# A change to a kernel

A Trainium2 kernel in Tile for eight cores. Each change is traced through the code before it is run; then its result is given, and at the end why.

## The inputs

From the reference program:

~~~python
kernel_name = 'mk_seq_postln_d1_jaxref_r8_83b021'
~~~

The reference program's inputs, by name, type and shape, before any split over the cores:

~~~text
L0_attn_embeddings: bfloat16 [8, 512, 128]
L0_attn_W_Q: bfloat16 [128, 128]
L0_attn_W_K: bfloat16 [128, 128]
L0_attn_W_V: bfloat16 [128, 128]
L0_ffn_gate_w: bfloat16 [128, 8]
L0_ffn_gate_b: bfloat16 [8]
L0_ffn_w1: bfloat16 [8, 128, 512]
L0_ffn_b1: bfloat16 [8, 512]
L0_ffn_w2: bfloat16 [8, 512, 128]
L0_ffn_b2: bfloat16 [8, 128]
L0_ffn_ln_g: bfloat16 [128]
L0_ffn_ln_b: bfloat16 [128]
~~~

## The kernel

This version passes the check below.

~~~python
import concourse.bass as bass
import concourse.tile as tile
from concourse import mybir
from concourse.libnrt import (
    PhysicalAddress,
    get_dma_mask_from_physical,
    logical_to_physical_core_id,
)
F32 = mybir.dt.float32
BF16 = mybir.dt.bfloat16
ALU = mybir.AluOpType
ACT = mybir.ActivationFunctionType
AX = mybir.AxisListType
ET = mybir.EngineType
NEG = -1.0e30
EPS = 1e-5
TEMP = 0.9
def input_shard_spec():
    return {"L0_attn_embeddings": (("core_a", "core_b", "hbm"), None, None)}
def _bcast(ap, parts):
    a = ap.unsqueeze(0)
    return a.broadcast_to([parts, *a.shape[1:]])
def kernel(tc, ins, outs):
    nc = tc.nc
    V, S, T, G = nc.vector, nc.scalar, nc.tensor, nc.gpsimd
    emb = ins["L0_attn_embeddings"]
    out = outs[0]
    scale = 1.0 / float(128.0) ** 0.5
    with (
        tc.sbuf_pool(name="const", bufs=1) as cp,
        tc.sbuf_pool(name="work", bufs=4) as wk,
        tc.sbuf_pool(name="hid", bufs=6) as hp,
        tc.psum_pool(name="ps", bufs=1) as ps,
    ):
        uid = [0]
        def bank(n):
            uid[0] += 1
            return ps.tile([128, 512], F32, name=f"b{uid[0]}", offset=2048 * n)
        def bankh(n):
            uid[0] += 1
            return ps.tile([128, 1024], BF16, name=f"b{uid[0]}", offset=2048 * n)
        def big(n):
            uid[0] += 1
            return ps.tile([128, 2, 512], F32, name=f"b{uid[0]}", offset=4096 * n)
        x_sb = cp.tile([128, 4, 128], BF16, name="x_sb")
        wq = cp.tile([128, 128], BF16, name="wq")
        wk_ = cp.tile([128, 128], BF16, name="wk")
        wva = cp.tile([128, 144], BF16, name="wva")
        gw = cp.tile([128, 8], BF16, name="gw")
        gb = cp.tile([128, 8], BF16, name="gb")
        w1 = cp.tile([128, 8, 512], BF16, name="w1")
        w1p = cp.tile([128, 8, 512], BF16, name="w1p")
        w2 = cp.tile([128, 8, 4, 128], BF16, name="w2")
        b2 = cp.tile([16, 2, 128], BF16, name="b2")
        lng = cp.tile([128, 128], BF16, name="lng")
        lnb = cp.tile([128, 128], BF16, name="lnb")
        w1d = ins["L0_ffn_w1"]
        w2d = ins["L0_ffn_w2"]
        def load_w1(es):
            nc.sync.dma_start(out=w1[:, es], in_=w1d[es].rearrange("e d f -> d e f"))
        def load_w2(es):
            nc.sync.dma_start(out=w2[:, es], in_=w2d[es].rearrange("e (p q) d -> p e q d", q=4))
        V.memset(b2[:], 0.0)
        nc.sync.dma_start(out=x_sb[:], in_=emb[0].rearrange("(c p) d -> p c d", p=128))
        nc.sync.dma_start(out=wq[:], in_=ins["L0_attn_W_Q"][:, :])
        nc.sync.dma_start(out=wk_[:], in_=ins["L0_attn_W_K"][:, :])
        nc.sync.dma_start(out=wva[:, 0:128], in_=ins["L0_attn_W_V"][:, :])
        nc.sync.dma_start(out=gw[:], in_=ins["L0_ffn_gate_w"][:, :])
        load_w1(slice(0, 1))
        row = cp.tile([128, 7, 512], BF16, name="row")
        def load_row(es):
            nc.sync.dma_start(out=row[:, es.start - 1:es.stop - 1], in_=_bcast(w1d[es, 127, :], 128))
        for es in (slice(1, 3), slice(3, 6)):
            load_row(es)
            load_w1(es)
            if es.start == 1:
                nc.sync.dma_start(out=gb[:], in_=_bcast(ins["L0_ffn_gate_b"][:], 128))
        load_w1(slice(6, 8))
        nc.sync.dma_start(out=w1p[127:128].rearrange("o e f -> o (e f)"),
                          in_=ins["L0_ffn_b1"][:, :].rearrange("e f -> (e f)").unsqueeze(0))
        load_w2(slice(0, 2))
        load_row(slice(6, 8))
        load_w2(slice(2, 4))
        load_w2(slice(4, 8))
        for k in range(2):
            nc.sync.dma_start(out=b2[8 * k:8 * k + 8, k], in_=ins["L0_ffn_b2"][:, :])
        nc.sync.dma_start(out=lnb[:], in_=_bcast(ins["L0_ffn_ln_b"][:], 128))
        nc.sync.dma_start(out=lng[:], in_=_bcast(ins["L0_ffn_ln_g"][:], 128))
        gath = [cp.tile([128, 7, 128], BF16, name=f"gath{c}") for c in range(4)]
        groups = [list(range(8))]
        with (
            tc.collective(replica_groups=groups, shared_outs=[g[:] for g in gath], sems=4) as cc,
            tc.manual_schedule(engines={ET.PE, ET.Activation, ET.DVE, ET.Pool}),
        ):
            recv = cc.sems
            negones = cp.tile([128, 128], BF16, name="negones")
            V.memset(negones[:], -1.0)
            ident = cp.tile([128, 128], BF16, name="ident")
            V.memset(ident[:], 0.0)
            dummy = cp.tile([128, 1], F32, name="dummy")
            V.memset(dummy[:], 0.0)
            S.activation(dummy[:], dummy[:], ACT.Exp)
            G.affine_select(out=ident[:], in_=ident[:], compare_op=ALU.not_equal, fill=1.0,
                            base=0, pattern=[[-1, 128]], channel_multiplier=1)
            wide = negones[:].unsqueeze(1).broadcast_to([128, 2, 128])
            wt = bank(7)
            def warm(k):
                for _ in range(k):
                    T.matmul(wt[:, 0:256].rearrange("p (a b) -> p a b", b=128), negones[:], wide)
            warm(10)
            maskq = cp.tile([128, 128], BF16, name="maskq")
            V.memset(maskq[:], 0.0)
            G.affine_select(out=maskq[:], in_=maskq[:], compare_op=ALU.is_ge, fill=NEG,
                            base=0, pattern=[[-1, 128]], channel_multiplier=1)
            maskk = cp.tile([128, 128], BF16, name="maskk")
            V.memset(maskk[:], 0.0)
            G.affine_select(out=maskk[:], in_=maskk[:], compare_op=ALU.is_ge, fill=NEG,
                            base=0, pattern=[[1, 128]], channel_multiplier=-1)
            a0 = cp.tile([128, 128], BF16, name="a0")
            G.affine_select(out=a0[:], in_=ident[:], compare_op=ALU.not_equal, fill=-1.0,
                            base=-127, pattern=[[0, 128]], channel_multiplier=1)
            ones = cp.tile([128, 128], BF16, name="ones")
            V.memset(ones[:], 1.0)
            mhalf = cp.tile([128, 1], F32, name="mhalf")
            V.memset(mhalf[:], -0.5)
            va = cp.tile([128, 4, 137], BF16, name="va")
            V.memset(va[:, :, 136:137], 1.0)
            x1b = cp.tile([128, 4, 128], BF16, name="x1b")
            V.memset(x1b[:, :, 127:128], 1.0)
            tieb = cp.tile([128, 8], F32, name="tieb")
            for e in range(8):
                V.memset(tieb[:, e:e + 1], -1e-6 * e)
            xt = cp.tile([128, 512], BF16, name="xt")
            qt = cp.tile([128, 512], BF16, name="qt")
            kt = cp.tile([128, 512], BF16, name="kt")
            for a in range(2):
                xt_ps = bankh(a)
                hs = slice(a * 256, a * 256 + 256)
                for b in range(2):
                    T.transpose(xt_ps[:, b * 128:(b + 1) * 128], x_sb[:, 2 * a + b, :], ident[:])
                (V.tensor_copy if a == 0 else S.copy)(xt[:, hs], xt_ps[:, 0:256])
            warm(2)
            for a in range(2):
                hs = slice(a * 256, a * 256 + 256)
                q_ps = bank(2 + 2 * a)
                T.matmul(q_ps[:, 0:256], wq[:], xt[:, hs])
                S.copy(qt[:, hs], q_ps[:, 0:256])
                k_ps = bank(3 + 2 * a)
                T.matmul(k_ps[:, 0:256], wk_[:], xt[:, hs])
                V.tensor_copy(kt[:, hs], k_ps[:, 0:256])
            xe = cp.tile([128, 4, 136], F32, name="xe")
            G.tensor_copy(xe[:, :, 0:128], x_sb[:])
            sp = [None] * 4
            m = [wk.tile([128, 1], F32, name="m") for _ in range(4)]
            dg = [wk.tile([128, 128], BF16, name="dg") for _ in range(4)]
            pt = [wk.tile([128, 512], BF16, name="pt") for _ in range(4)]
            def qi(i):
                return qt[:, i * 128:(i + 1) * 128]
            def s_mm(i):
                n = (i + 1) * 128
                T.matmul(sp[i][0], qi(i), kt[:, 0:n], start=True, stop=False)
                T.matmul(sp[i][0][:, n - 128:n], ident[:], maskq[:], start=False, stop=True)
            def s_max(i):
                V.reduce_max(m[i][:], sp[i][0], axis=AX.X)
                V.tensor_scalar(dg[i][:], ident[:], m[i][:], None, ALU.mult)
            def st_mm(i):
                st = sp[i][1]
                for j in range(i + 1):
                    sj = st[:, j * 128:(j + 1) * 128]
                    T.matmul(sj, kt[:, j * 128:(j + 1) * 128], qi(i), start=True, stop=False)
                    if j == i:
                        T.matmul(sj, ident[:], maskk[:], start=False, stop=False)
                    T.matmul(sj, negones[:], dg[i][:], start=False, stop=True)
            def exps(i):
                S.activation(pt[i][:, 0:(i + 1) * 128], sp[i][1], ACT.Exp, scale=scale)
            def prep(e, wp):
                T.matmul(wp, a0[:], w1[:, e, :])
            def prep_out(e, wp):
                S.copy(w1p[0:127, e, :], wp[0:127])
            w1q = w1p[:].rearrange("d e (p q) -> d e q p", q=4)
            def s_bank(n, i):
                return bank(n)[:, 0:(i + 1) * 128]
            def prep1(e, n):
                wp = bank(n)
                prep(e, wp[:])
                prep_out(e, wp[:])
            wvt_ps = bankh(6)
            T.transpose(wvt_ps[:, 0:128], wva[:, 0:128], ident[:])
            wvt = cp.tile([128, 128], BF16, name="wvt")
            S.copy(wvt[:], wvt_ps[:, 0:128])
            G.tensor_copy(wva[:, 136:144], gw[:])
            sp[0] = (s_bank(0, 0), s_bank(4, 0))
            sp[1] = (s_bank(1, 1), s_bank(5, 1))
            s_mm(0)
            s_max(0)
            s_mm(1)
            s_max(1)
            sm_ps = bank(6)
            T.matmul(sm_ps[:, 0:8], wvt[:], gw[:])
            T.matmul(sm_ps[:, 8:16], ones[:], gw[:])
            S.copy(wva[:, 128:136], sm_ps[:, 0:8])
            csgb = cp.tile([128, 16], F32, name="csgb")
            S.copy(csgb[:, 0:8], sm_ps[:, 8:16])
            def sub(e):
                G.tensor_tensor(w1p[0:127, e, :], w1[0:127, e, :], row[0:127, e - 1, :], ALU.subtract)
            sub(1)
            sub(2)
            G.tensor_tensor(csgb[:, 8:16], gb[:], tieb[:], ALU.add)
            prep1(0, 7)
            sp[2] = (s_bank(2, 2), s_bank(0, 2))
            s_mm(2)
            s_max(2)
            st_mm(0)
            exps(0)
            def vproj(a):
                v_ps = bank(6 + a)
                for b in range(2):
                    c = 2 * a + b
                    T.matmul(v_ps[:, b * 144:b * 144 + 144], xt[:, c * 128:(c + 1) * 128], wva[:])
                v3 = v_ps[:, 0:288].rearrange("p (b n) -> p b n", b=2)
                S.copy(va[:, 2 * a:2 * a + 2, 0:136], v3[:, :, 0:136])
                S.copy(xe[:, 2 * a:2 * a + 2, 128:136], v3[:, :, 136:144])
            vproj(0)
            st_mm(1)
            exps(1)
            sp[3] = (s_bank(3, 3), s_bank(1, 3))
            s_mm(3)
            y = cp.tile([128, 4, 136], F32, name="y")
            mv = cp.tile([128, 4, 2], F32, name="mv")
            rstd = cp.tile([128, 4], F32, name="rstd")
            x1T = cp.tile([128, 4, 128], BF16, name="x1T")
            logit = cp.tile([128, 4, 8], F32, name="logit")
            m8 = cp.tile([128, 4, 8], F32, name="m8")
            p = cp.tile([128, 4, 8], F32, name="p")
            acc = cp.tile([128, 4, 128], F32, name="acc")
            xb = cp.tile([128, 4, 128], F32, name="xb")
            op = [None] * 4
            def pv(i, n):
                op[i] = bank(n)
                for j in range(i + 1):
                    T.matmul(op[i][:, 0:137], pt[i][:, j * 128:(j + 1) * 128], va[:, j, :],
                             start=(j == 0), stop=(j == i))
            def ln1(i):
                V.scalar_tensor_tensor(y[:, i, :], xe[:, i, :], op[i][:, 136:137], op[i][:, 0:136],
                                       ALU.mult, ALU.add)
                er2 = wk.tile([128, 1], F32, name="er2")
                V.tensor_scalar(er2[:], op[i][:, 136:137], EPS, op[i][:, 136:137], ALU.mult, ALU.mult)
                yield
                bs = wk.tile([128, 6], F32, name="bs")
                V.bn_stats(bs[:], y[:, i, 0:128])
                yield
                V.bn_aggr(mv[:, i, :], bs[:])
                yield
                ve = wk.tile([128, 1], F32, name="ve")
                V.tensor_scalar(ve[:], mv[:, i, 1:2], er2[:], None, ALU.add)
                G.tensor_tensor(rstd[:, i:i + 1], ve[:], mhalf[:], ALU.pow)
                yield
                V.tensor_scalar(x1b[:, i, 0:127], y[:, i, 0:127], mv[:, i, 0:1], rstd[:, i:i + 1],
                                ALU.subtract, ALU.mult)
                yield
            def x1t_mm(i, n, copy):
                tp = bankh(n)
                T.transpose(tp[:, 0:128], x1b[:, i, :], ident[:])
                copy(x1T[:, i, :], tp[:, 0:128])
            def gate(a, n0, n1):
                t2 = slice(2 * a, 2 * a + 2)
                sh = [128, 2, 8]
                cs = csgb[:, 0:8].unsqueeze(1).broadcast_to(sh)
                gbb = csgb[:, 8:16].unsqueeze(1).broadcast_to(sh)
                lg = logit[:, t2, :]
                V.tensor_tensor(lg, cs, mv[:, t2, 0:1].broadcast_to(sh), ALU.mult)
                yield
                V.tensor_tensor(lg, y[:, t2, 128:136], lg, ALU.subtract)
                yield
                V.tensor_tensor(lg, lg, rstd[:, t2].unsqueeze(2).broadcast_to(sh), ALU.mult)
                yield
                V.tensor_tensor(lg, lg, gbb, ALU.add)
                yield
                for i in (2 * a, 2 * a + 1):
                    V.max(m8[:, i, :], logit[:, i, :])
                yield
                nb = wk.tile([128, 2], F32, name="nb")
                V.tensor_tensor(nb[:], m8[:, t2, 0], m8[:, t2, 1], ALU.add)
                kp = wk.tile(sh, F32, name="kp")
                V.tensor_tensor(kp[:], lg, m8[:, t2, 1:2].broadcast_to(sh), ALU.is_ge)
                yield
                z = wk.tile(sh, F32, name="z")
                V.scalar_tensor_tensor(z[:], lg, 2.0, nb[:].unsqueeze(2).broadcast_to(sh), ALU.mult, ALU.subtract)
                th = wk.tile(sh, F32, name="th")
                S.activation(th[:], z[:], ACT.Tanh, scale=0.5 / TEMP)
                yield
                V.tensor_scalar(th[:], th[:], 0.5, 0.5, ALU.mult, ALU.add)
                yield
                V.tensor_tensor(p[:, t2, :], kp[:], th[:], ALU.mult)
                pb = wk.tile([128, 16], BF16, name="pb")
                V.tensor_tensor(pb[:].rearrange("p (a e) -> p a e", a=2), kp[:], th[:], ALU.mult)
                yield
                tp = bankh(n0)
                T.transpose(tp[0:16, 0:128], pb[:], ident[:])
                pT = wk.tile([16, 128], BF16, name="pT")
                (V.tensor_copy if a == 0 else S.copy)(pT[:], tp[0:16, 0:128])
                yield
                bp = bank(n1)
                T.matmul(bp[:, 0:256], pT[:], b2[:].rearrange("k a d -> k (a d)"))
                bpv = bp[:, 0:256].rearrange("p (a d) -> p a d", a=2)
                if a == 0:
                    V.tensor_tensor(acc[:, t2, :], bpv, acc[:, t2, :], ALU.add)
                else:
                    S.copy(acc[:, t2, :], bpv)
                yield
            def resid(i):
                G.tensor_scalar(xb[:, i, :], y[:, i, 0:128], mv[:, i, 0:1], rstd[:, i:i + 1], ALU.subtract, ALU.mult)
                G.tensor_tensor(xb[:, i, :], xb[:, i, :], lnb[:], ALU.add)
            w1q = w1p[:].rearrange("d e (p q) -> d e q p", q=4)
            hps, hsb = {}, {}
            def ffn1(i, a, n):
                for b in range(2):
                    h_ps = bank(2 * n + b)
                    for f in range(4):
                        T.matmul(h_ps[:, f * 128:(f + 1) * 128], w1q[:, 2 * a + b, f, :], x1T[:, i, :])
                    h = hp.tile([128, 512], BF16, name="h")
                    S.activation(h[:], h_ps[:], ACT.Gelu)
                    hsb[i, a, b] = h
            yb = {}
            def ffn2(i, a, n, n2=None):
                y_ps = bank(n)
                yb[i, a] = ys = [y_ps[:, 0:128], y_ps[:, 128:256] if n2 is None else bank(n2)[:, 0:128]]
                for b in range(2):
                    e = 2 * a + b
                    h = hsb[i, a, b]
                    for f in range(4):
                        T.matmul(ys[b], h[:, f * 128:(f + 1) * 128], w2[:, e, f, :],
                                 start=(f == 0), stop=(f == 3))
            def combine(i, a, g=None):
                for b in range(2):
                    e = 2 * a + b
                    if e == 0 and i < 2:
                        V.tensor_scalar(acc[:, i, :], yb[i, a][b], p[:, i, e:e + 1], None, ALU.mult)
                    else:
                        V.scalar_tensor_tensor(acc[:, i, :], yb[i, a][b], p[:, i, e:e + 1],
                                               acc[:, i, :], ALU.mult, ALU.add)
                    if b == 0 and g is not None:
                        go(g)
            epst = cp.tile([128, 1], F32, name="epst")
            V.memset(epst[:], EPS)
            def moments(src):
                bs = wk.tile([128, 6], F32, name="bs")
                V.bn_stats(bs[:], src)
                yield
                mv2 = wk.tile([128, 2], F32, name="mv2")
                V.bn_aggr(mv2[:], bs[:])
                yield
                return mv2
            def rsqrt(mv2):
                ve = wk.tile([128, 1], F32, name="ve")
                G.tensor_scalar(ve[:], mv2[:, 1:2], EPS, None, ALU.add)
                rs2 = wk.tile([128, 1], F32, name="rs2")
                G.tensor_tensor(rs2[:], ve[:], mhalf[:], ALU.pow)
                return rs2
            def finish(i):
                t = wk.tile([128, 128], F32, name="t")
                u = wk.tile([128, 128], F32, name="u")
                res = wk.tile([128, 128], BF16, name="res")
                if i < 3:
                    mv2 = yield from moments(acc[:, i, :])
                    rs2 = rsqrt(mv2)
                    V.scalar_tensor_tensor(u[:], acc[:, i, :], mv2[:, 0:1], lng[:], ALU.subtract, ALU.mult)
                    yield
                    V.scalar_tensor_tensor(t[:], u[:], rs2[:], xb[:, i, :], ALU.mult, ALU.add)
                    yield
                    mv3 = yield from moments(t[:])
                    rs3 = rsqrt(mv3)
                    yield
                    (G if i == 2 else V).tensor_scalar(res[:], t[:], mv3[:, 0:1], rs3[:], ALU.subtract, ALU.mult)
                else:
                    mv2 = yield from moments(acc[:, i, :])
                    sg = wk.tile([128, 1], F32, name="sg")
                    S.activation(sg[:], mv2[:, 1:2], ACT.Sqrt, bias=epst[:])
                    V.scalar_tensor_tensor(u[:], acc[:, i, :], mv2[:, 0:1], lng[:], ALU.subtract, ALU.mult)
                    e2 = wk.tile([128, 1], F32, name="e2")
                    V.tensor_scalar(e2[:], mv2[:, 1:2], EPS, EPS, ALU.add, ALU.mult)
                    V.scalar_tensor_tensor(t[:], xb[:, i, :], sg[:], u[:], ALU.mult, ALU.add)
                    mv3 = yield from moments(t[:])
                    sg3 = wk.tile([128, 1], F32, name="sg3")
                    S.activation(sg3[:], mv3[:, 1:2], ACT.Sqrt, bias=e2[:])
                    rs3 = wk.tile([128, 1], F32, name="rs3")
                    V.reciprocal(rs3[:], sg3[:])
                    V.tensor_scalar(res[:], t[:], mv3[:, 0:1], rs3[:], ALU.subtract, ALU.mult)
                ts = slice(i * 128, (i + 1) * 128)
                for arm in tc.SwitchCoreId([ET.Pool, ET.SP], n=256):
                    rank = arm.logical % 8
                    base = arm.logical - rank
                    if rank:
                        dst = logical_to_physical_core_id(base, arm.node_id_4)
                        pa = PhysicalAddress.from_phys(dst, node_id=arm.node_id_4)
                        cc.remote_dma(
                            gath[i][:, rank - 1], res[:], remote_sem=recv[i], pid=pa.pnc, routing_id=pa.rid,
                            dma_engine_mask=get_dma_mask_from_physical(arm.pa.phys, dst),
                        )
                    else:
                        cc.wait_entry_barrier(synchronizes=[gath[i][:]])
                        nc.sync.dma_start(out=out[0, ts], in_=res[:])
                        inc = sum(
                            get_dma_mask_from_physical(
                                logical_to_physical_core_id(base + k, arm.node_id_4), arm.pa.phys
                            ).bit_count()
                            for k in range(1, 8)
                        )
                        cc.wait_inc(recv[i], inc, acquire=[gath[i][:]])
                        nc.sync.dma_start(out=out[1:8, ts].rearrange("r p d -> p r d"), in_=gath[i][:])
                yield
            def run(*gens):
                live = list(gens)
                while live:
                    for g in list(live):
                        if next(g, g) is g:
                            live.remove(g)
            def some(queue, k):
                while queue and k:
                    if next(queue[0], queue) is queue:
                        queue.pop(0)
                    else:
                        k -= 1
            L = [ln1(i) for i in range(4)]
            def go(g, k=1):
                for _ in range(k):
                    next(g, None)
            vproj(1)
            pv(0, 6)
            st_mm(2)
            exps(2)
            s_max(3)
            pv(1, 7)
            st_mm(3)
            exps(3)
            S.activation(dummy[:], dummy[:], ACT.Gelu)
            go(L[0], 3)
            go(L[1])
            go(L[0])
            go(L[1], 3)
            go(L[0])
            pv(2, 4)
            pv(3, 5)
            go(L[2])
            x1t_mm(0, 2, V.tensor_copy)
            ffn1(0, 0, 0)
            go(L[1])
            for e in range(3, 6):
                sub(e)
            g0, g1 = gate(0, 4, 4), gate(1, 4, 4)
            go(g0)
            go(L[2])
            go(g0)
            go(L[2])
            x1t_mm(1, 3, V.tensor_copy)
            ffn1(1, 0, 1)
            go(g0)
            go(L[3])
            go(g0, 2)
            go(L[2])
            go(g0)
            go(L[3])
            ffn1(0, 1, 0)
            go(g0)
            go(L[3], 2)
            sub(6)
            sub(7)
            ffn2(0, 0, 5)
            go(g0, 2)
            combine(0, 0)
            go(L[2])
            ffn1(1, 1, 1)
            ffn2(1, 0, 6)
            go(g0)
            combine(1, 0)
            go(L[3])
            ffn1(0, 2, 0)
            ffn2(0, 1, 7)
            go(g0)
            x1t_mm(2, 4, V.tensor_copy)
            go(g1)
            combine(0, 1, g1)
            ffn1(1, 2, 1)
            ffn2(1, 1, 5)
            go(g1)
            x1t_mm(3, 4, V.tensor_copy)
            combine(1, 1, g1)
            ffn1(0, 3, 0)
            ffn2(0, 2, 6)
            go(g1)
            combine(0, 2, g1)
            go(g1)
            ffn1(1, 3, 1)
            ffn2(1, 2, 7)
            go(g1)
            combine(1, 2, g1)
            for i in range(4):
                resid(i)
            F = [finish(i) for i in range(4)]
            ffn1(2, 0, 0)
            ffn2(0, 3, 5)
            go(g1)
            combine(0, 3)
            ffn1(2, 1, 1)
            ffn2(1, 3, 6)
            go(g1)
            go(F[0])
            combine(1, 3, F[0])
            ffn1(2, 2, 0)
            ffn2(2, 0, 7)
            go(F[0])
            go(F[1])
            combine(2, 0, F[1])
            ffn1(2, 3, 1)
            ffn2(2, 1, 5)
            go(F[0])
            go(F[1])
            combine(2, 1, F[0])
            ffn1(3, 0, 0)
            ffn2(2, 2, 6)
            go(F[0])
            go(F[1])
            combine(2, 2, F[1])
            go(F[0])
            ffn1(3, 1, 1)
            ffn2(2, 3, 7)
            go(F[1], 2)
            combine(2, 3, F[0])
            ffn1(3, 2, 0)
            ffn2(3, 0, 5)
            go(F[2])
            combine(3, 0, F[2])
            go(F[2])
            ffn1(3, 3, 1)
            S.activation(dummy[:], dummy[:], ACT.Sqrt)
            ffn2(3, 1, 6)
            go(F[1])
            combine(3, 1, F[2])
            ffn2(3, 2, 7)
            go(F[2])
            combine(3, 2, F[2])
            go(F[2])
            ffn2(3, 3, 5, 4)
            combine(3, 3, F[2])
            go(F[3], 20)
~~~

## The check

Each version is built for the chip and then run in the instruction-level simulator with its race detector on. The run must end, and the outputs must be finite and agree with the reference within bounds. A version can fail by a data race, a semaphore race, a deadlock, NaN or inf, wrong values, a read of memory that it has not written, or a refusal by the build. The simulator fills memory that was never written with NaN and refuses most reads of bytes that still belong to an earlier tile. Tile gives a tile its slot at its first write; tiles of one tag take their slots in the order in which the code first writes them, while other ready work may be reordered; a deadlock over slots is found when the kernel is built.

## Change 1, to the kernel above

~~~diff
--- before.py
+++ after.py
@@ -104,7 +104,7 @@
                             base=0, pattern=[[-1, 128]], channel_multiplier=1)
             wide = negones[:].unsqueeze(1).broadcast_to([128, 2, 128])
             wt = bank(7)
-            def warm(k):
+            def warm(k, wt=wt):
                 for _ in range(k):
                     T.matmul(wt[:, 0:256].rearrange("p (a b) -> p a b", b=128), negones[:], wide)
             warm(10)
@@ -286,6 +286,8 @@
                 yield
                 z = wk.tile(sh, F32, name="z")
                 V.scalar_tensor_tensor(z[:], lg, 2.0, nb[:].unsqueeze(2).broadcast_to(sh), ALU.mult, ALU.subtract)
+                if a:
+                    yield
                 th = wk.tile(sh, F32, name="th")
                 S.activation(th[:], z[:], ACT.Tanh, scale=0.5 / TEMP)
                 yield
@@ -371,7 +373,7 @@
                     mv3 = yield from moments(t[:])
                     rs3 = rsqrt(mv3)
                     yield
-                    (G if i == 2 else V).tensor_scalar(res[:], t[:], mv3[:, 0:1], rs3[:], ALU.subtract, ALU.mult)
+                    (V if i == 0 else G).tensor_scalar(res[:], t[:], mv3[:, 0:1], rs3[:], ALU.subtract, ALU.mult)
                 else:
                     mv2 = yield from moments(acc[:, i, :])
                     sg = wk.tile([128, 1], F32, name="sg")
@@ -441,6 +443,7 @@
             go(L[0])
             pv(2, 4)
             pv(3, 5)
+            warm(4, bank(1))
             go(L[2])
             x1t_mm(0, 2, V.tensor_copy)
             ffn1(0, 0, 0)
@@ -468,28 +471,25 @@
             ffn2(0, 0, 5)
             go(g0, 2)
             combine(0, 0)
-            go(L[2])
             ffn1(1, 1, 1)
             ffn2(1, 0, 6)
-            go(g0)
+            go(L[2])
             combine(1, 0)
-            go(L[3])
             ffn1(0, 2, 0)
             ffn2(0, 1, 7)
-            go(g0)
+            go(L[3])
+            combine(0, 1)
             x1t_mm(2, 4, V.tensor_copy)
             go(g1)
-            combine(0, 1, g1)
             ffn1(1, 2, 1)
             ffn2(1, 1, 5)
-            go(g1)
+            combine(1, 1, g1)
             x1t_mm(3, 4, V.tensor_copy)
-            combine(1, 1, g1)
             ffn1(0, 3, 0)
             ffn2(0, 2, 6)
             go(g1)
             combine(0, 2, g1)
-            go(g1)
+            go(g0)
             ffn1(1, 3, 1)
             ffn2(1, 2, 7)
             go(g1)
@@ -497,17 +497,20 @@
             for i in range(4):
                 resid(i)
             F = [finish(i) for i in range(4)]
+            go(g1)
             ffn1(2, 0, 0)
             ffn2(0, 3, 5)
-            go(g1)
-            combine(0, 3)
+            go(g0)
+            go(g1)
+            combine(0, 3, g1)
             ffn1(2, 1, 1)
             ffn2(1, 3, 6)
-            go(g1)
             go(F[0])
+            go(g1)
             combine(1, 3, F[0])
             ffn1(2, 2, 0)
             ffn2(2, 0, 7)
+            go(g1)
             go(F[0])
             go(F[1])
             combine(2, 0, F[1])
@@ -535,11 +538,12 @@
             S.activation(dummy[:], dummy[:], ACT.Sqrt)
             ffn2(3, 1, 6)
             go(F[1])
-            combine(3, 1, F[2])
+            combine(3, 1)
             ffn2(3, 2, 7)
-            go(F[2])
             combine(3, 2, F[2])
-            go(F[2])
             ffn2(3, 3, 5, 4)
             combine(3, 3, F[2])
+            go(F[2], 2)
+            go(F[3], 2)
+            go(F[2], 9)
             go(F[3], 20)
~~~

### Trace

**Step 1. The hunks in order.**
- Hunk 1: `warm(k, wt=wt)` takes the target tile as a default argument; the old calls keep bank 7.
- Hunk 2: `gate` gets `if a: yield` between `z` and `th`; tags `z` and `th` (4 buffers each) and the number of advances `g1` needs are touched.
- Hunk 3: the final `res` of tiles 1 and 2 goes to `G`, only tile 0 stays on `V`; tags `t`, `mv2`, `rs2`, `res`.
- Hunk 4: `warm(4, bank(1))` after `pv(3, 5)`; a new PSUM tile on bank 1.
- Hunk 5: advances of `g0`, `g1`, `L[2]`, `L[3]` move or go; `combine(0, 1)` loses its `g1`; banks 4 to 7, `acc`, `p`, `x1T`.
- Hunk 6: advances of `g0` and `g1` around `combine(0, 3, g1)`, `combine(1, 3, F[0])` and `ffn2(2, 0, 7)`; `acc`.
- Hunk 7: advances of `F[2]` and `F[3]` near the end; `acc`, the `finish` tags, `gath`.

**Step 2. Does `warm(4, bank(1))` damage bank 1?** The earlier tile there is `sp[3][1]`, whose last reader is `exps(3)`, issued before `pv(2, 4)`. The next user is `ffn1(0, 0, 0)`, whose h_ps tiles are banks 0 and 1. The warm tile is only written, by TensorE, and nothing reads it. `negones` and `wide` were filled by `V.memset(negones[:], -1.0)` long before. The output is 2 x 128 = 256 fp32 columns, 1024 bytes, inside one 2 KiB bank. The default argument `wt=wt` is evaluated after `wt = bank(7)`, so `warm(10)` and `warm(2)` are unchanged. The new tile is ordered after the ScalarE read of the old one by Tile's tracking of overlapping tiles. No fault here.

**Step 3. Is `res` on GpSimd legal for tile 1?** The operands are `t`, `mv3[:, 0:1]` and `rs3`, all SBUF tiles from `wk`. The Trainium skill's PSUM page bars GpSimd from PSUM, and none of these lives there. `rs3` is itself written by `G` in `rsqrt`; that is a same-engine dependency, but Tile tracks the tile. The `remote_dma` reads `res` after that write. This closes.

**Step 4. Are the `L` generators still finished before their readers?** `ln1` has 5 segments. Before hunk 5, `L[2]` has had 4 advances: one after `warm`, one after each of the first two `go(g0)`, and one after `go(g0, 2)`. `L[3]` has had 1 + 1 + 2 = 4. The new `go(L[2])` after `ffn2(1, 0, 6)` writes `x1b[:, 2, 0:127]`; `x1t_mm(2, 4, V.tensor_copy)` comes later. The new `go(L[3])` after `ffn2(0, 1, 7)` precedes `x1t_mm(3, 4, ...)`. The `mv` and `rstd` values that `g1` reads come from segments 3 and 4, done earlier. In order.

**Step 5. Does `g0` reach its end, and in time?** For `a == 0` there are 11 segments: product, subtract, rstd, gbb, max, nb/kp, z/th, th affine, p/pb, transpose/pT, matmul/acc. Advances through `go(g0, 2)` before `combine(0, 0)`: 1, 1, 1, 2, 1, 1, 2 = 9, so `p[:, 0:2]` is written before `combine(0, 0)`. The new `go(g0)` before `ffn1(1, 3, 1)` is 10, and the one after `ffn2(0, 3, 5)` is 11. Segment 11 does `acc[:, t2, :] = bpv + acc[:, t2, :]`; `combine(0, 0)` and `combine(1, 0)` wrote tiles 0 and 1 by then with `V.tensor_scalar`. `F[0]` first reads `acc[:, 0, :]` after `combine(0, 3, g1)`. The addition commutes with the combines, so moving it does not lose a term. Its banks, `bankh(4)` then `bank(4)`, follow the two `x1t_mm(..., 4, ...)` uses in issue order. `g0` is complete.

**Step 6. Does `g1` reach its end?** With `if a: yield`, the segments for `a == 1` are:
1 product, 2 subtract, 3 rstd, 4 gbb, 5 max, 6 nb/kp, 7 z, 8 th, 9 th affine, 10 p/pb, 11 transpose/pT, 12 matmul and `S.copy(acc[:, t2, :], bpv)`.

Advances in the changed code, in order:
- `go(g1)` after `x1t_mm(2, ...)`: 1.
- `combine(1, 1, g1)`: 2, since `b == 0` happens once per call.
- `go(g1)` after `ffn2(0, 2, 6)`: 3.
- `combine(0, 2, g1)`: 4.
- `go(g1)` after `ffn2(1, 2, 7)`: 5.
- `combine(1, 2, g1)`, an unchanged line between hunks 5 and 6: 6.
- `go(g1)` after `F = [...]`: 7.
- `go(g1)` after `go(g0)`: 8.
- `combine(0, 3, g1)`: 9.
- `go(g1)` after `go(F[0])`: 10.
- `go(g1)` after `ffn2(2, 0, 7)`: 11.

No later line names `g1`. The passing code has go, combine(0,1), go, combine(1,1), go, combine(0,2), go, go, combine(1,2), go, go = 11 against 11 segments, so the count agrees there. Here 12 are needed and 11 are given.

**Step 7. What does the missing segment leave undone?** Segment 12 is the only place where `acc[:, 2:4, :]` gets its first value, by `S.copy(acc[:, t2, :], bpv)`. `combine` initialises only under `if e == 0 and i < 2`. For `combine(2, 0, F[1])`, `e = 0` and `i = 2`, so it takes `V.scalar_tensor_tensor(acc[:, i, :], yb, p, acc[:, i, :], ALU.mult, ALU.add)`, which reads `acc[:, 2, :]`. `acc` comes from `cp` with `bufs=1`, has no memset, and only tiles 0 and 1 have been written. The 512 bytes per partition of tile 2 are therefore never written; `combine(3, 0, F[2])` meets the same for tile 3. `p[:, 2:4]` is ready, because segment 10 ran.

**Step 8. What form does it take?** The const slot of `acc` is not inherited from an earlier tile, and Tile has seen writes to that tile, so nothing printed makes the build object. The unwritten bytes hold the simulator's NaN. NaN plus a finite product is NaN, so `acc[:, 2, :]` becomes NaN and passes through `moments`, `u`, `t` and `res` into rows 256 to 383 of every output.

**Step 9. Remaining places.** `finish` for `i < 3` has 8 segments. `F[0]` and `F[1]` keep 8 advances each. `F[2]` gets 3 through the `go(F[2])` after `combine(3, 0, F[2])`, then `combine(3, 2, F[2])` 4, `combine(3, 3, F[2])` 5, `go(F[2], 2)` 7, and `go(F[2], 9)` completes it. `F[3]` starts after `combine(3, 3, F[2])` and needs 5 segments; 2 + 20 cover them. The tags `t`, `u`, `res` have one tile per `i`, four against four buffers. `mv2` takes eight tiles over four slots, each freed by readers issued before the reuse. No cycle appears.

**Step 10. Weighing.** One fault is certain on every schedule: `g1` stops one segment short, so `acc[:, 2:4, :]` is accumulated onto unwritten SBUF. It is a read of unwritten memory in cause, but the bytes belong to no earlier tile, so the forecast is that NaN is what shows first, at `combine(2, 0, F[1])`.

Verdict before the run: it produces NaN or inf (chance of passing: 3 in 100).

### Result

The version read memory that it had not written, or went out of bounds.

~~~text
concourse.bass_interp.WorkerFailure: Worker process crashed during simulation: 1 (exit code 1), 2 (exit code 1), 3 (exit code 1), 4 (exit code 1), 5 (exit code 1), 6 (exit code 1), 7 (exit code 1), 8 (exit code 1)
Worker 1 raised RuntimeError: Attempt to read data for sbuf tensor acc_302 (id: 59) accessed memory that's uninitialized
(The other workers' errors are in this exception's `raised`, and on stderr.)
~~~

## Trying a fix

Steps 6 and 7 found it. The message's `acc_302` (id 59) is `acc`, uninitialized in tiles 2 and 3 because `g1` gets 11 advances for 12 segments; all eight workers stop. One further advance before `combine(2, 0, F[1])` supplies it.

~~~diff
--- before.py
+++ after.py
@@ -511,5 +511,5 @@
             ffn1(2, 2, 0)
             ffn2(2, 0, 7)
-            go(g1)
+            go(g1, 2)
             go(F[0])
             go(F[1])
~~~

`go(g1, 2)` runs segments 11 and 12 together, so `S.copy` fills `acc[:, 2:4, :]` before `combine(2, 0, F[1])` reads it, and the new yield stays. Bank 4 holds the transpose and then the bias product; `pT` is copied between them, and earlier bank 4 readers are already issued. `g0` has its 11 advances and the `finish` generators reach their ends. A second fault in the reordered tail, hidden so far, is the remaining risk. Chance of passing: 90 in 100.

The patched version passed the check.

The run confirms the twelfth segment as the cure; the patched version was not run on a chip. In the patched version segments 11 and 12 of `g1` are issued back to back, so no other TensorE work stands between the transpose and the bias matmul that waits for `pT`. Every hunk of the change stays, though no run tested one alone. The printed code shows no other place to mend.

## Why change 1 failed

The deciding rule, a write before the first read, comes from the code and the message. Before the change 11 segments met 11 advances, which protected the same `combine`. On a chip, not run, the `b2` term is missing and whatever lies in those bytes is added, so the values would be wrong.

The trace in hindsight. The cause was right, but the forecast form was not. Step 6 decided it, and step 7 followed it to the unwritten `acc[:, 2:4, :]`; the recount agrees.

Step 8 is false in "NaN plus a finite product is NaN, so `acc[:, 2, :]` becomes NaN": the simulator refused the read as uninitialized, so no such sum was formed. Step 10 is false in "NaN is what shows first": that refused read came first. Both guessed at how the simulator treats such a read. Step 1 is also inexact, without effect on the verdict, in saying that only tile 0 stays on `V`: tile 3 writes its `res` with `V.tensor_scalar` in the `else` branch.

The result settles that the build accepted the program and that the unwritten `acc` is the first fault met. The patched version's pass leaves no fault that the check found in the other changed places, bank 1 and the `res` on GpSimd among them.

To carry over. When a yield is added to a generator that is advanced by hand, or its advances are moved or removed, count its segments against every advance, those inside helpers such as `combine` included, and check that the segment giving a buffer its first value runs before the buffer is accumulated onto.
